# A change to a kernel

A Trainium2 kernel in raw Bass for eight cores. Each change is traced through the code before it is run; then its result is given, and at the end why.

## The inputs

From the reference program:

~~~python
kernel_name = 'mk_seq_postln_d1_jaxref_r4_c762b7'
~~~

The reference program's inputs, by name, type and shape, before any split over the cores:

~~~text
L0_attn_x: float32 [2, 2048, 256]
L0_attn_ln1_g: float32 [256]
L0_attn_ln1_b: float32 [256]
L0_attn_Wq: float32 [256, 1024]
L0_attn_Wk: float32 [256, 1024]
L0_attn_Wv: float32 [256, 1024]
L0_attn_Wo: float32 [1024, 256]
L0_attn_ln2_g: float32 [256]
L0_attn_ln2_b: float32 [256]
L0_attn_Wf1: float32 [256, 1024]
L0_attn_Wf2: float32 [1024, 256]
L0_ffn_q_w: float32 [256, 256]
L0_ffn_q_b: float32 [256]
L0_ffn_k_w: float32 [256, 128]
L0_ffn_k_b: float32 [128]
L0_ffn_v_w: float32 [256, 128]
L0_ffn_v_b: float32 [128]
L0_ffn_o_w: float32 [256, 256]
L0_ffn_o_b: float32 [256]
L0_ffn_router_w: float32 [256, 8]
L0_ffn_router_b: float32 [8]
L0_ffn_w1: float32 [8, 256, 512]
L0_ffn_b1: float32 [8, 512]
L0_ffn_w2: float32 [8, 512, 256]
L0_ffn_b2: float32 [8, 256]
~~~

## The kernel

This version passes the check below. Parts that the changes do not touch are left out, as marked.

~~~python
from contextlib import ExitStack
import concourse.bass as bass
from concourse import mybir
F32 = mybir.dt.float32
BF16 = mybir.dt.bfloat16
U32 = mybir.dt.uint32
F32R = mybir.dt.float32r
ACT = mybir.ActivationFunctionType
ALU = mybir.AluOpType
AX = mybir.AxisListType
P = 128
B, T, D = 2, 2048, 256
ST = 512
NT = ST // P
STEPS = T // ST
CORES = B * STEPS
DC = D // P
H = 16
DH = 64
PAIRS = H // 2
DF = 1024
FC = DF // P
LAT = D // 2
KPH = LAT // H
VW = KPH + 1
PARTS = 2
E = 8
EF = 2 * D
# ... lines 29 to 38 left out
        self.sem, self.n = sem, 0
# ... lines 40 to 42 left out
def linear_attention_stage(nc, a, scratch, x3_own):
    ctx = ExitStack()
    with ctx:
        def sb(name, shape, dt=F32):
            return ctx.enter_context(nc.sbuf_tensor(name, shape, dt))
        def bank(name):
            return ctx.enter_context(nc.psum_tensor(name, [P, 512], F32))
        def sem(name):
            return ctx.enter_context(nc.semaphore(name))
        wk, wq, wv = (sb(n, [P, 2, DC, H * DH], F32R) for n in ("wk", "wq", "wv"))
        wf1 = sb("wf1", [P, 2, DC, DF], F32R)
        wf2 = sb("wf2", [P, 2, FC, D], F32R)
        wo = sb("wo", [P, PAIRS, D])
        qw, kw, vw = (sb(n, [P, DC, LAT]) for n in ("qw", "kw", "vw"))
        ln1g, ln1b, ln2g, ln2b = (sb(n, [P, DC]) for n in ("ln1g", "ln1b", "ln2g", "ln2b"))
        qb, kb = sb("qb", [LAT, 1]), sb("kb", [LAT, 1])
        vb = sb("vb", [P, LAT])
# ... lines 60 to 63 left out
        x_norm = sb("x_norm", [P, NT, D])
        x = sb("x", [P, NT, D])
        xn = sb("xn", [P, NT, D])
        feat_parts = sb("feat_parts", [P, 2, DC, ST], F32R)
# ... lines 68 to 75 left out
        ex = sb("ex", [P, 2, ST])
        feat = ex
        qT = sb("qT", [P, PAIRS, ST])
        kT = sb("kT", [P, PAIRS, ST])
        work = sb("work", [P, 8, ST])
# ... lines 81 to 89 left out
        feat2_parts = sb("feat2_parts", [P, 2, DC, ST], F32R)
        hidden_parts = sb("hidden_parts", [P, 2, 2, ST], F32R)
        vt = sb("vt", [P, H, DH + 1])
        den = sb("den", [P, 2, 2, 4])
        state = sb("state", [P, PAIRS, 2, DH + 1])
        x1 = sb("x1", [P, NT, D])
        y = x1
        x3 = sb("x3", [P, NT, D])
        parts = [sb("parts", [P, PARTS, ST], F32R)[:, :, :], qT[:, 0:PARTS, :].bitcast(F32R)]
# ... lines 99 to 111 left out
        w_ld = sem("w_ld")
# ... lines 113 to 144 left out
        FFN = [bank[:, 0:D] for bank in (NUM[0], NUM[1], U, TR)]
# ... lines 146 to 154 left out
        def _(sp):
# ... lines 156 to 159 left out
            sp.dma_start(wo[:, :, :], by_chunk(a["L0_attn_Wo"])).then_inc(w_ld, 16)
            for dst, name in ((kw, "L0_ffn_k_w"), (vw, "L0_ffn_v_w")):
                sp.dma_start(dst[:, :, :], by_chunk(a[name])).then_inc(w_ld, 16)
            q_cols = by_chunk(a["L0_ffn_q_w"]).rearrange("p c (h d) -> p c h d", h=H)
            for c in range(DC):
                sp.dma_start(qw[:, c, :].rearrange("p (h d) -> p h d", h=H), q_cols[:, c, :, 0:KPH]).then_inc(w_ld, 16)
            def store_values(g):
                sp.wait_ge(v2_taken, g + 1)
                sp.dma_start(scratch["v"][:, g * NT:(g + 1) * NT, :], vst[:, :, :]).then_inc(v_stored, 16)
            sp.wait_ge(ones_made, 1)
            minus_ones = hidden_parts[:, :, :, :].rearrange("p a b s -> p (a b s)").bitcast(F32)
            sp.dma_start(scratch["k"][:, STACKED, :, :], minus_ones).then_inc(ones_stored, 16)
            sp.dma_start(scratch["q"][:, STACKED, :, :], minus_ones[:, 0:ST]).then_inc(ones_stored, 16)
            for g in range(STEPS + 1):
# ... lines 174 to 176 left out
                for j in range(STACKED):
                    if g < STEPS:
                        sp.dma_start(scratch["k"][:, j, :, g * ST:(g + 1) * ST], parts[0][:, K_ROWS[j], :].bitcast(F32)).then_inc(parts_stored, 16)
                    else:
                        sp.dma_start(scratch["q"][:, j, :, :], parts[1][:, Q_ROWS[j], :].bitcast(F32)).then_inc(parts_stored, 16)
# ... lines 182 to 186 left out
        def _(pool):
# ... lines 188 to 206 left out
            def split_late(i, w, name):
                src = by_chunk(a[name])
                n = w.shape[2] // 2
                for half in range(2):
                    rows = slice(half * n, half * n + n)
                    stage = x3[:, :, :].rearrange("p t d -> p (t d)").rearrange("p (c k) -> p c k", c=n)
                    pool.dma_start(stage, src[:, rows, :]).then_inc(late_ld, 16)
                    loaded.n += 16
                    pool.wait_ge(late_ld, loaded.n)
                    for k in range(2):
                        part = (slice(None), slice(k * 512, k * 512 + 512)) if n == 1 else (slice(2 * k, 2 * k + 2), slice(None))
                        high, low = (w[:, m, rows, :][:, part[0], part[1]] for m in range(2))
                        pool.tensor_copy(high, stage[:, part[0], part[1]]).then_inc(late_split[i], 1)
                        pool.wait_ge(late_split[i], 4 * half + 2 * k + 1)
                        pool.tensor_tensor(low, stage[:, part[0], part[1]], high, ALU.subtract).then_inc(late_split[i], 1)
# ... lines 222 to 228 left out
            def body(g, first, last):
# ... lines 230 to 239 left out
                root1(1, slice(0, NT - 1), 2 * g + 1)
                root1(1, slice(NT - 1, NT), 2 * g + 2)
# ... lines 242 to 250 left out
            root1(2, slice(0, NT - 1), STEPS)
            root1(2, slice(NT - 1, NT), STEPS + 1)
        W_ALL = 16 * 5
        @block.vector
        def _(v):
            own = Steps(dve)
            def split_input(i, half):
                w = (wk, wq)[i]
                cols = slice(512 * half, 512 * half + 512)
                v.wait_ge(in_ld[i], 16)
                for c in range(DC):
                    v.tensor_copy(w[:, 0, c, cols], staged(i)[:, c, cols]).then_inc(in_split[i], 1)
                v.wait_ge(in_split[i], 4 * half + 2)
                for c in range(DC):
                    v.tensor_tensor(w[:, 1, c, cols], staged(i)[:, c, cols], w[:, 0, c, cols],
                                    ALU.subtract).then_inc(in_split[i], 1)
            def split_feat(g, c):
# ... lines 268 to 272 left out
                v.tensor_tensor(feat_parts[:, 1, c, :], feat[:, c, :], feat_parts[:, 0, c, :], ALU.subtract).then_inc(feat_split, 1)
# ... lines 274 to 281 left out
            def normalise(k, g, src, dst):
                v.wait_ge(rstd_ready[k], g + 1)
                for t in range(NT):
                    v.tensor_scalar(dst[:, t, :], src(t), meanvar[:, t, 0:1], rstd[:, t:t + 1],
                                    ALU.subtract, ALU.mult).then_inc(norm_ready[k], 1)
            def statistics1(k, tiles, source, counts):
# ... lines 288 to 294 left out
                cols = slice(tiles[0], tiles[-1] + 1)
                v.tensor_scalar(var_eps1[:, cols], meanvar1[:, cols, 1], EPS_LN, None, ALU.add).then_inc(var_ready[k], 1)
            def residual_statistics(g, tiles):
                statistics1(1, tiles, u_taken, lambda t: g * U_USES + (3 * t + 3 if t < NT - 1 else U_USES))
            def normalise1(k, tiles, done):
                v.wait_ge(rstd_ready[k], done)
                for t in tiles:
                    v.tensor_scalar(x3[:, t, :], y_tile(t), meanvar1[:, t, 0:1], rstd1[:, t:t + 1],
                                    ALU.subtract, ALU.mult).then_inc(norm_ready[k], 1)
# ... lines 304 to 315 left out
            def update(g, ch, half, use):
                v.wait_ge(u_full, g * U_USES + use + 1)
                pairs = slice(4 * half, 4 * half + 4)
                for o in range(2):
                    rows = slice(o * DH, (o + 1) * DH)
                    add = v.tensor_tensor(state[rows, pairs, o, :], state[rows, pairs, o, :],
                                          U[rows, 0:4 * (DH + 1)].rearrange("p (i w) -> p i w", i=4), ALU.add)
# ... lines 323 to 337 left out
            def residual(g, ch, use):
# ... lines 339 to 341 left out
                v.tensor_tensor(x1[:, ch, :], U[:, 0:D], x[:, ch, :], ALU.add).then_inc(u_taken, 1)
            def next_values(g):
# ... lines 344 to 346 left out
                v.tensor_tensor(vst[:, :, :], V2[:, :].rearrange("p (t n) -> p t n", t=NT),
                                vb[:, :].rearrange("p (o n) -> p o n", o=1).broadcast_to([P, NT, LAT]), ALU.add).then_inc(v2_taken, 1)
            def split_first(g):
# ... lines 350 to 352 left out
                place = g // STEPS
                own.mark(v.tensor_copy(parts[place][:, 0, :], proj[:, place, :]))
            def split_others(g):
                place = g // STEPS
                v.wait_ge(dve, own.n)
                v.tensor_tensor(parts[place][:, 1, :], proj[:, place, :], parts[place][:, 0, :],
                                ALU.subtract).then_inc(parts_ready, 1)
# ... lines 360 to 368 left out
            def split_feat2(g):
                for c in range(DC):
# ... lines 371 to 373 left out
                    v.tensor_tensor(feat2_parts[:, 1, c, :], feat2[:, c, :], feat2_parts[:, 0, c, :],
                                    ALU.subtract).then_inc(feat2_split, 1)
            def split_hidden(g, j):
# ... lines 377 to 384 left out
                v.tensor_tensor(low, gelu[j % 3], high,
                                ALU.subtract).then_inc(hidden_split, 1)
# ... lines 387 to 505 left out
        def _(s):
# ... lines 507 to 509 left out
            s.dma_start(qb[:, :], a["L0_ffn_q_b"].rearrange("(h e d) -> h e d", h=H, e=2)[:, 0, :]
# ... lines 511 to 513 left out
            s.dma_start(vb[:, :], a["L0_ffn_v_b"].rearrange("(o n) -> o n", o=1).broadcast_to([P, LAT])).then_inc(small_ld, 16)
# ... lines 515 to 599 left out
        def _(pe):
# ... lines 601 to 654 left out
            def turn_keys(g, ch, half):
                if ch:
                    pe.wait_ge(o_taken, g * 8 + 2 * ch - 1 + half)
                elif half:
                    pe.wait_ge(keys_taken, g * 8 + 1)
                elif g:
                    pe.wait_ge(ffn_taken, g * NT)
                turn([kT[:, 4 * half + i, ch * P:(ch + 1) * P] for i in range(4)], keys_turned)
            def scores(g, ch, half):
# ... lines 664 to 667 left out
                for i in range(4):
                    pair = 4 * half + i
                    for o in range(2):
                        rows = slice(o * DH, (o + 1) * DH)
                        last = pe.matmul(KQ[o][:, i * P:(i + 1) * P], kT[rows, pair, ch * P:(ch + 1) * P],
                                         qT[rows, pair, ch * P:(ch + 1) * P], start=True, stop=True)
# ... lines 674 to 688 left out
            def output_pair(g, ch, half, i):
                n = 2 * ch + half
                if i == 0:
                    if n:
                        pe.wait_ge(o_ready, g * 8 + n)
                    elif g:
# ... lines 695 to 711 left out
            def turn_outputs(g, ch, half):
# ... lines 713 to 718 left out
                elif ch < NT - 1:
# ... lines 720 to 724 left out
            def attention_out(g, ch, use):
                free_update_bank(g, use)
                if g == 0 and ch == 0:
                    pe.wait_ge(w_ld, W_ALL)
                pe.wait_ge(o_taken, g * 8 + 2 * ch + 2)
                project(U[:, 0:D], lambda c: oT[:, c, :], lambda c: wo[:, c, :], u_full, PAIRS)
            def next_values(g):
                pe.wait_ge(norm_taken[2], g * DC + DC)
                for t in range(NT):
                    for c in range(DC):
                        last = pe.matmul(V2[:, t * LAT:(t + 1) * LAT], feat3[:, c, t * P:(t + 1) * P], vw[:, c, :],
# ... lines 736 to 744 left out
            def body(g, first, last):
# ... lines 746 to 783 left out
                state_update(g, NT - 1, 1, 3 * NT - 2)
                turn_outputs(g, NT - 1, 1)
                if not first:
                    next_keys(g - 1, g * 8 + 8)
                attention_out(g, NT - 1, 3 * NT - 1)
                if not last:
                    pe.wait_ge(v_taken, g * 8 + 8)
                    if not first:
                        pe.wait_ge(proj_taken, g)
                    for n in range(K_EARLY):
                        key_projection(g + 1, n)
                for c in range(DC):
                    turn_norm(1, g, c, x3)
                if last:
                    next_values(g - 1)
                if not last:
                    for n in range(K_EARLY, PAIRS):
                        key_projection(g + 1, n)
                def hidden(j):
                    if j == 0:
                        pe.wait_ge(feat2_split, g * DC + DC)
                        if first:
                            pe.wait_ge(late_split[1], 8)
                            pe.wait_ge(late_split[2], 8)
                    if j >= 4:
                        pe.wait_ge(hidden_ready, g * FC + j - 3)
                    elif last:
                        pe.wait_ge(proj_taken, g)
                        if j == 3:
                            pe.wait_ge(v2_taken, g)
                    else:
                        pe.wait_ge(k_phi, (g + 1) * PAIRS + PAIRS - 3 + j)
                    split_project(HIDDEN_BANKS[j % 4][:, :], lambda i, c: wf1[:, i, c, j * P:(j + 1) * P],
                                  lambda i, c: feat2_parts[:, i, c, :], hidden_full)
                def hidden_out(j):
                    pe.wait_ge(hidden_split, g * FC + j + 1)
                    if j == 0:
                        pe.wait_ge(o_ready, g * 8 + 8)
                        pe.wait_ge(u_taken, g * U_USES + U_USES)
                        pe.wait_ge(norm_taken[1], g * DC + DC)
                    for t in range(NT):
                        for k, (h, w) in enumerate(((0, 0), (0, 1), (1, 0))):
                            last_mm = pe.matmul(FFN[t], hidden_parts[:, j % 2, h, t * P:(t + 1) * P], wf2[:, w, j, :],
                                                start=(j == 0 and k == 0), stop=(j == FC - 1 and k == 2))
                        if j == FC - 1:
                            last_mm.then_inc(ffn_full, 1)
                    if j < FC - 1:
                        last_mm.then_inc(hidden_used, 1)
                for j in range(4):
                    hidden(j)
                for j in range(4, FC):
                    hidden_out(j - 4)
                    hidden(j)
                for j in range(FC - 4, FC):
                    hidden_out(j)
                    if j >= FC - 3 and j < FC - 1 and not last:
                        query_projection(g + 1, j - FC + 3)
            pe.wait_ge(made, 3)
            for c in range(DC):
                turn_norm(0, 0, c, xn)
            for n in range(PAIRS):
                if n % 4 == 0:
                    pe.wait_ge(in_split[0], n + 4)
                key_projection(0, n)
            pe.wait_ge(in_split[1], 8)
            pe.wait_ge(set_up, 2)
            for g in range(STEPS):
                body(g, g == 0, g == STEPS - 1)
            for c in range(DC):
                turn_norm(2, STEPS - 1, c, x3)
            pe.wait_ge(own_added, STEPS)
            for c in range(DC):
                turn_norm(3, 0, c, x3_own)
            next_keys(STEPS - 1, STEPS * 8)
            own_queries()
            next_values(STEPS - 1)
KEY_TILES = T // P
RG = 32
GROUPS = P // RG
UNITS = 2 * NT
# ... lines 864 to 877 stand in the diff
    turns = max(h - 1, 0) + (1 if h and u >= TURNED_AFTER else 0)
    sums = max(h - 3, 0) + (1 if h >= 3 and u >= SUMMED_AFTER else 0)
    return h * UNITS + u + turns + sums
def turn_slot(h):
    return raw_slot(h + 1, TURNED_AFTER) - 1 if h < H - 1 else raw_slot(H - 1, UNITS - 1) + 1
def sum_slot(h):
    return raw_slot(h + 3, SUMMED_AFTER) - 1 if h < H - 3 else turn_slot(H - 1) + 1 + h - (H - 3)
class ExpertConstants:
    def __init__(self, nc, ctx):
        def sb(name, shape, dt=F32):
            return ctx.enter_context(nc.sbuf_tensor(name, shape, dt))
        self.ow, self.rw = sb("ow", [P, D]), sb("rw", [P, DC, E])
        self.ob, self.b1 = sb("ob", [P, DC]), sb("b1", [P, E, EC])
        self.rb, self.b2 = sb("rb", [P, NT, E]), sb("b2", [E, D])
        self.ident = sb("c_ident", [P, P])
        self.iota_i, self.iota = sb("iota_i", [P, E], mybir.dt.int32), sb("iota", [P, E])
        self.minus_half = sb("c_minus_half", [P, 1])
        self.ao = sb("ao", [LAT, ST])
        self.ld = ctx.enter_context(nc.semaphore("c_ld"))
        self.made = ctx.enter_context(nc.semaphore("c_made"))
        self.LD = 16 * (5 + NT)
def load_expert_constants(sp, a, ec):
    sp.dma_start(ec.ow[:, :], a["L0_ffn_o_w"][0:LAT, :]).then_inc(ec.ld, 16)
    sp.dma_start(ec.rw[:, :, :], a["L0_ffn_router_w"].rearrange("(c p) e -> p c e", p=P)).then_inc(ec.ld, 16)
    sp.dma_start(ec.b2[:, :], a["L0_ffn_b2"]).then_inc(ec.ld, 16)
    sp.dma_start(ec.ob[:, :], a["L0_ffn_o_b"].rearrange("(c p) -> p c", p=P),
                 allow_slow_non_contiguous=True).then_inc(ec.ld, 16)
    sp.dma_start(ec.b1[:, :, :], a["L0_ffn_b1"].rearrange("e (j p) -> p e j", p=P),
                 allow_slow_non_contiguous=True).then_inc(ec.ld, 16)
    for t in range(NT):
        sp.dma_start(ec.rb[:, t, :], a["L0_ffn_router_b"].rearrange("(o n) -> o n", o=1).broadcast_to([P, E])).then_inc(ec.ld, 16)
def make_expert_constants(pool, ec):
    pool.iota(ec.iota_i[:, :], pattern=[[1, E]], base=0, channel_multiplier=0).then_inc(ec.made, 1)
    pool.wait_ge(ec.made, 3)
    pool.tensor_copy(ec.iota[:, :], ec.iota_i[:, :]).then_inc(ec.made, 1)
    pool.memset(ec.minus_half[:, :], -0.5).then_inc(ec.made, 1)
    pool.wait_ge(ec.made, 5)
    pool.wait_ge(ec.ld, ec.LD)
def softmax_attention_stage(nc, a, scratch, w1, w2, ec):
    ctx = ExitStack()
    with ctx:
        def sb(name, shape, dt=F32):
            return ctx.enter_context(nc.sbuf_tensor(name, shape, dt))
        def ps(name, shape, dt=F32):
            return ctx.enter_context(nc.psum_tensor(name, shape, dt))
# ... lines 923 to 940 stand in the diff
        AV = ps("av", [P, 512])
# ... lines 942 to 969 stand in the diff
                    for i in range(2):
# ... lines 971 to 999 stand in the diff
            pool.affine_select(out=ec.ident[:, :], in_=ec.ident[:, :], compare_op=ALU.not_equal, fill=1.0, base=0,
                               pattern=[[-1, P]], channel_multiplier=1).then_inc(ec.made, 1)
            pool.wait_ge(v_set, 1)
            pool.wait_ge(v_ld, 16)
            pool.tensor_copy(v_all[:, :, :, 0:KPH].rearrange("p c h d -> p (c h) d"),
                             v_in.rearrange("p c (h d) -> p (c h) d", d=KPH)).then_inc(v_set, 1)
            pool.memset(pick[:, :], 0.0).then_inc(picked, 1)
            for q in range(PARTIALS):
                pool.wait_ge(picked, q + 1)
                pool.affine_select(out=pick[:, :], in_=pick[:, :], compare_op=ALU.not_equal, fill=1.0, base=-q * VM,
# ... lines 1010 to 1021 stand in the diff
                    pool.wait_ge(shift_ld[h % 2], h // 2 * SHIFT_LD)
                high, low = (top_rows[:, h % 2, i, :] for i in range(2))
                pool.tensor_copy(high, top[:, h % 2, :]).then_inc(rows_high, 1)
                pool.wait_ge(rows_high, h + 1)
                pool.tensor_tensor(low, top[:, h % 2, :], high, ALU.subtract).then_inc(rows_ready, 1)
# ... lines 1027 to 1039 stand in the diff
                n = raw_slot(h, u)
                v.wait_ge(slot_full, n + 1)
                v.tensor_reduce(tops[:, h % 2, half, tile:tile + 1], S1[n % 2][:, :], axis=AX.X, op=ALU.max).then_inc(slot_taken, 1)
            def take_rows(h):
                n = turn_slot(h)
                if h >= 2:
                    v.wait_ge(rows_ready, h - 1)
                v.wait_ge(slot_full, n + 1)
                v.tensor_reduce(top[:, h % 2, :], S1[n % 2][0:NT, 0:2 * P].rearrange("t (f s) -> t s f", f=2),
                                axis=AX.X, op=ALU.max).then_inc(slot_taken, 1)
            def take_sums(h):
                n = sum_slot(h)
                v.wait_ge(slot_full, n + 1)
                v.tensor_copy(sums[:, h, :, :], S1[n % 2][:, 0:NT * VW].rearrange("p (t w) -> p t w", t=NT)).then_inc(slot_taken, 1)
            def weigh_outputs(heads, count, done):
                v.wait_ge(slot_taken, sum_slot(heads.stop - 1) + 1)
                v.reciprocal(shares[:, heads, :, :], sums[:, heads, :, KPH:VW]).then_inc(shares_ready, 1)
                v.wait_ge(shares_ready, done)
                v.tensor_tensor(ao_rows[:, :, heads, :].rearrange("p t h d -> p h t d"), sums[:, heads, :, 0:KPH],
                                shares[:, heads, :, :].broadcast_to([P, count, NT, KPH]), ALU.mult).then_inc(ao_ready, 1)
            for h in range(H):
                for u in range(UNITS):
                    if h and u == TURNED_AFTER:
                        take_rows(h - 1)
                    if h >= 3 and u == SUMMED_AFTER:
                        take_sums(h - 3)
                    maxima(h, u)
# ... lines 1067 to 1073 stand in the diff
            v.wait_ge(ao_turned, 1)
            v.tensor_copy(ec.ao[:, :], AO_TURNED[:, :]).then_inc(av_clear, 1)
            v.wait_ge(av_clear, 2)
        @block.scalar
        def _(s):
            def take_output(h):
                s.wait_ge(av_quad, (h + 1) * QUADS)
                if h >= 2:
                    s.wait_ge(slot_full, sum_slot(h - 2) + 1)
# ... lines 1083 to 1088 stand in the diff
                if r % KEY_TILES == 2 and r >= KEY_TILES:
                    take_output(r // KEY_TILES - 1)
            take_output(H - 1)
        @block.tensor
        def _(pe):
            def free_slot(n):
                if n >= 2:
                    pe.wait_ge(slot_taken, n - 1)
                return S1[n % 2]
            def raw(h, u):
                tile, half = divmod(u, 2)
                if u == 0:
                    pe.wait_ge(stack_ld[h], STACK_LD)
                into = free_slot(raw_slot(h, u))
                for part in range(2):
# ... lines 1104 to 1110 stand in the diff
                into = free_slot(turn_slot(h))
                if h == 0:
                    pe.wait_ge(ec.made, 2)
                for half in range(2):
                    last = pe.transpose(into[0:NT, half * P:(half + 1) * P], tops[:, h % 2, half, :], ec.ident[:, :])
                last.then_inc(slot_full, 1)
            def sum_parts(h):
                pe.wait_ge(av_taken, h + 1)
                into = free_slot(sum_slot(h))
                if h == 0:
                    pe.wait_ge(picked, PARTIALS + 1)
                for t in range(NT):
                    last = pe.matmul(into[:, t * VW:(t + 1) * VW], av_out[:, h % 2, t * P:(t + 1) * P], pick[:, :],
                                     start=True, stop=True)
                last.then_inc(slot_full, 1)
            def ahead(i):
                h, u = divmod(i, UNITS)
                if h < H:
                    raw(h, u)
                if 1 <= h <= H and u == TURNED_AFTER - 1:
                    turn_tops(h - 1)
                if 3 <= h <= H + 1 and u == SUMMED_AFTER - 1:
                    sum_parts(h - 3)
            def shifted(r):
# ... lines 1135 to 1147 stand in the diff
                if k == 0:
                    pe.wait_ge(av_clear, 1)
                    pe.wait_ge(v_set, 2)
                if quad == 0 and h:
                    pe.wait_ge(av_taken, h)
# ... lines 1153 to 1159 stand in the diff
                ahead(i)
            shifted(0)
            shifted(1)
            for k in range(H * QUADS):
                at = k * PARTIALS
                shifted(at + 2)
                ahead(LEAD + 2 * k)
                shifted(at + 3)
                if k:
                    weigh(k - 1)
                shifted(at + 4)
                ahead(LEAD + 2 * k + 1)
                shifted(at + 5)
            weigh(H * QUADS - 1)
            sum_parts(H - 1)
            pe.wait_ge(ao_ready, 2)
            for t in range(NT):
                last = pe.transpose(AO_TURNED[:, t * P:(t + 1) * P], ao_rows[:, t, :, :].rearrange("p h d -> p (h d)"), ec.ident[:, :])
            last.then_inc(ao_turned, 1)
def experts_stage(nc, scratch, ec, x3, w1, w2, out):
    ctx = ExitStack()
    with ctx:
        def sb(name, shape, dt=F32):
            return ctx.enter_context(nc.sbuf_tensor(name, shape, dt))
        def bank(name):
            return ctx.enter_context(nc.psum_tensor(name, [P, 512], F32))
        def sem(name):
            return ctx.enter_context(nc.semaphore(name))
        ow, rw, ob, b1, rb, b2 = ec.ow, ec.rw, ec.ob, ec.b1, ec.rb, ec.b2
        ident, iota, minus_half = ec.ident, ec.iota, ec.minus_half
        aoT = ec.ao
        moe, res = sb("moe", [P, NT, D]), sb("res", [P, NT, D])
        mlaT = sb("mlaT", [P, DC, ST])
        mla_parts = sb("mla_parts", [P, 2, DC, ST], F32R)
        logits = sb("logits", [P, NT, E])
        probs = sb("probs", [P, NT, E])
        small = sb("small", [P, NT])
        weight_sum = sb("weight_sum", [P, NT])
        best = sb("best", [P, NT, 8])
        best_at = sb("best_at", [P, NT, 8], U32)
        at_f = sb("at_f", [P, NT, 2])
        weight = sb("weight", [P, NT, 2])
        chosen = sb("chosen", [P, 2, NT, E])
        comb = sb("comb", [P, NT, E])
        combT = sb("combT", [E, ST])
        gelu = sb("gelu", [P, 2, ST])
        h1 = sb("h1", [P, 2, 2, EC, ST], F32R)
        stats = sb("c_stats", [P, NT, 6])
        meanvar = sb("c_meanvar", [P, NT, 2])
        var_eps, rstd = sb("c_var_eps", [P, NT]), sb("c_rstd", [P, NT])
        A = [bank("h1_0"), bank("h1_1")]
        H2 = [bank(f"h2_{t}") for t in range(NT)]
        R, CT = bank("router"), bank("comb_ps")
        out_stored = sem("out_stored")
        acc_full, acc_taken = sem("c_acc_full"), sem("c_acc_taken")
        mla_split = sem("mla_split")
        h1_split = sem("h1_split")
        h2_full, h2_taken = sem("h2_full"), sem("h2_taken")
        logits_full, logits_ready, exp_ready, comb_ready = (sem(n) for n in ("logits_full", "logits_ready", "c_exp", "comb_ready"))
        combT_full, combT_ready = sem("combT_full"), sem("combT_ready")
        var_ready, rstd_ready, res_ready = sem("c_var"), sem("c_rstd_ready"), sem("res_ready")
        dve = sem("c_dve")
        A_USES, H2_USES = DC + E * EC, (E + 1) * NT
        BIAS_AT = 3
        def h2_use(e):
            return NT * (BIAS_AT if e is None else e + (e >= BIAS_AT))
        PRODUCTS = ((0, 0), (0, 1), (1, 0))
        block = ctx.enter_context(nc.Block())
        @block.gpsimd
        def _(pool):
            for t in range(NT):
                pool.wait_ge(var_ready, t + 1)
                pool.tensor_tensor(rstd[:, t:t + 1], var_eps[:, t:t + 1], minus_half[:, :], ALU.pow).then_inc(rstd_ready, 1)
        @block.sync
        def _(sp):
            outs = out.rearrange("(n p) d -> p n d", p=P)
            for t in range(NT):
                sp.wait_ge(res_ready, t + 1)
                sp.dma_start(outs[:, t, :], res[:, t, :]).then_inc(out_stored, 16)
            sp.wait_ge(out_stored, 16 * NT)
        @block.vector
        def _(v):
            own = Steps(dve)
            def step(instruction):
                own.mark(instruction)
                v.wait_ge(dve, own.n)
            def by_expert(column):
                return column.rearrange("p (t o) -> p t o", o=1).broadcast_to([P, NT, E])
            def split(high, low, src, done):
                step(v.tensor_copy(high, src))
                v.tensor_tensor(low, src, high, ALU.subtract).then_inc(done, 1)
            def split_mla():
                for c in range(DC):
                    v.wait_ge(acc_taken, c + 1)
                    split(mla_parts[:, 0, c, :], mla_parts[:, 1, c, :], mlaT[:, c, :], mla_split)
            def split_hidden(e, j):
                v.wait_ge(acc_taken, DC + e * EC + j + 1)
# ... lines 1257 to 1259 left out
            def route():
                v.wait_ge(logits_full, 1)
                step(v.tensor_tensor(logits[:, :, :], R[:, 0:NT * E].rearrange("p (t e) -> p t e", t=NT), rb[:, :, :], ALU.add))
                step(v.tensor_reduce(small[:, :], logits[:, :, :], axis=AX.X, op=ALU.max))
                v.tensor_tensor(logits[:, :, :], logits[:, :, :], by_expert(small[:, :]), ALU.subtract).then_inc(logits_ready, 1)
# ... lines 1265 to 1291 left out
            def combine_tile(e, t):
# ... lines 1293 to 1296 left out
                if e is None:
                    i = v.tensor_tensor(moe[:, t, :], H2[t][:, 0:D], moe[:, t, :], ALU.add)
                elif e == 0:
                    i = v.tensor_scalar(moe[:, t, :], H2[t][:, 0:D], comb[:, t, 0:1], None, ALU.mult)
                else:
                    i = v.scalar_tensor_tensor(moe[:, t, :], H2[t][:, 0:D], comb[:, t, e:e + 1], moe[:, t, :],
# ... lines 1303 to 1314 left out
            def normalise(t):
                v.wait_ge(rstd_ready, t + 1)
                v.tensor_scalar(res[:, t, :], res[:, t, :], meanvar[:, t, 0:1], rstd[:, t:t + 1],
                                ALU.subtract, ALU.mult).then_inc(res_ready, 1)
# ... lines 1319 to 1321 left out
            for e in range(E):
                for j in range(EC):
                    split_hidden(e, j)
                if e == BIAS_AT - 1:
                    v.wait_ge(combT_full, 1)
                    v.tensor_copy(combT[:, :], CT[0:E, :]).then_inc(combT_ready, 1)
# ... lines 1328 to 1332 left out
            for t in range(NT):
                combine_tile(E - 1, t)
# ... lines 1335 to 1339 left out
        def _(s):
# ... lines 1341 to 1345 left out
            for e in range(E):
# ... lines 1347 to 1353 left out
        def _(pe):
            def front():
# ... lines 1356 to 1358 left out
                for t in range(NT):
                    for c in range(DC):
                        last = pe.matmul(R[:, t * E:(t + 1) * E], mlaT[:, c, t * P:(t + 1) * P], rw[:, c, :],
# ... lines 1362 to 1376 left out
            def turn_weights():
                pe.wait_ge(comb_ready, 1)
                for t in range(NT):
                    last = pe.transpose(CT[0:E, t * P:(t + 1) * P], comb[:, t, :], ident[:, :])
                last.then_inc(combT_full, 1)
            def second_biases():
                pe.wait_ge(combT_ready, 1)
                for t in range(NT):
                    free_h2(h2_use(None) + t)
                    pe.matmul(H2[t][:, 0:D], combT[:, t * P:(t + 1) * P], b2[:, :], start=True, stop=True).then_inc(h2_full, 1)
            def expert_out(e):
                pe.wait_ge(h1_split, (e + 1) * EC)
                for t in range(NT):
                    free_h2(h2_use(e) + t)
                    for j in range(EC):
                        for i, (h, w) in enumerate(PRODUCTS):
                            last = pe.matmul(H2[t][:, 0:D], h1[:, e % 2, h, j, t * P:(t + 1) * P],
                                             w2[:, e, j // 2, w, (j % 2) * D:(j % 2 + 1) * D],
# ... lines 1395 to 1398 left out
            for e in range(1, E):
# ... lines 1400 to 1405 left out
            expert_out(E - 1)
def post_ln_block(nc, a, out):
    scratch = {
        "k": nc.dram_tensor("k_parts", [H, STACKED + 1, KPH, T], F32).ap(),
        "v": nc.dram_tensor("v_scratch", [P, T // P, LAT], F32).ap(),
        "q": nc.dram_tensor("q_parts", [H, STACKED + 1, KPH, ST], F32).ap(),
    }
    with nc.sbuf_tensor("x3_own", [P, NT, D], F32) as x3_own:
        linear_attention_stage(nc, a, scratch, x3_own)
        with (
            nc.sbuf_tensor("w1", [P, E, DC, 2, EF], F32R) as w1,
            nc.sbuf_tensor("w2", [P, E, 2, 2, EF], F32R) as w2,
            ExitStack() as small,
        ):
            ec = ExpertConstants(nc, small)
            softmax_attention_stage(nc, a, scratch, w1, w2, ec)
            experts_stage(nc, scratch, ec, x3_own, w1, w2, out)
# ... lines 1423 to 1425 left out
def kernel(**inputs):
# ... lines 1427 to 1433 left out
    aps["L0_attn_x"] = nc.dram_tensor("in_x", [T, D], F32, kind="ExternalInput").ap()
    aps["own_step"] = nc.dram_tensor("in_own_step", [P, STEPS], F32, kind="ExternalInput").ap()
    out = nc.dram_tensor("out", [ST, D], F32, kind="ExternalOutput").ap()
# ... lines 1437 to 1439 left out
    for core in range(CORES):
        batch, step = divmod(core, STEPS)
# ... lines 1442 to 1445 left out
    return np.concatenate([r.results[core]["out"] for core in range(CORES)]).reshape(B, T, D)
~~~

## The check

Each version is built for the chip and then run in the instruction-level simulator with its race detector on. The run must end, and the outputs must be finite and agree with the reference within bounds. A version can fail by a data race, a semaphore race, a deadlock, NaN or inf, wrong values, a read of memory that it has not written, or a refusal by the build. The simulator fills memory that was never written with NaN and refuses most reads of bytes that still belong to an earlier tile.

## Change 1, to the kernel above

~~~diff
--- before.py
+++ after.py
@@ -864,14 +864,16 @@
 VM = 32
 PARTIALS = P // VM
 QUADS = KEY_TILES // PARTIALS
-SETS = 4
+SETS = 3
 FOUR = 4
-PT = 10
+PT = 8
+W_SLOTS = 3
+W_PER_HEAD = 3
 SHIFT_BANKS = 3
 K_ROWS, Q_ROWS = (0, 1, 0), (0, 0, 1)
 STACKED = len(K_ROWS)
 RAW_ROWS = STACKED * KPH
-LEAD = UNITS + 6
+LEAD = UNITS + 4
 TURNED_AFTER = 2
 SUMMED_AFTER = 6
 def raw_slot(h, u):
@@ -923,18 +925,18 @@
         def sem(name):
             return ctx.enter_context(nc.semaphore(name))
         qs = sb("qs", [P, SETS, ST], F32R)
-        ks = sb("ks", [P, SETS, ST], F32R)
+        ks = sb("ks", [P, SETS, T], F32R)
         v_all = sb("v_all", [P, KEY_TILES, H, VW])
-        w_in = sb("w_in", [P, 2, FOUR, 512])
-        v_in = w_in[:, 1, :, :].rearrange("p i (c n) -> p (i c) n", n=LAT)
+        w_in = sb("w_in", [P, W_SLOTS, 512])
         pt = sb("pt", [P, PT, ST])
+        v_in = pt[:, PT - FOUR:PT, :].rearrange("p i (c n) -> p (i c) n", n=LAT)
         tops = sb("tops", [P, 2, 2, NT])
         top = sb("top", [NT, 2, P])
         top_rows = sb("top_rows", [NT, 2, 2, P], F32R)
         av_out = sb("av_out", [P, 2, ST])
         pick = sb("pick", [P, VW])
         sums = sb("sums", [P, H, NT, VW])
-        ao_rows = w_in[:, (E - 2) % 2, 0, :].rearrange("p (t h d) -> p t h d", t=NT, h=H)
+        ao_rows = w_in[:, 0, :].rearrange("p (t h d) -> p t h d", t=NT, h=H)
         shares = sb("shares", [P, H, NT, 1])
         S1 = [ps(f"raw{i}", [P, 1024]) for i in range(2)]
         S2 = [ps(f"shifted{i}", [P, 512]) for i in range(SHIFT_BANKS)]
@@ -942,28 +944,32 @@
         AO_TURNED = S2[0]
         stack_ld = [sem(f"stack_ld{h}") for h in range(H)]
         shift_ld = [sem(f"shift_ld{i}") for i in range(2)]
-        w_ld = [sem(f"b_w_ld{i}") for i in range(2)]
+        w_ld = [sem(f"b_w_ld{i}") for i in range(W_SLOTS)]
         w_split = sem("w_split")
         picked, av_clear = sem("picked"), sem("av_clear")
         v_ld, v_set = sem("v_ld"), sem("v_set")
+        k_clear = sem("k_clear")
         slot_full, slot_taken = sem("slot_full"), sem("slot_taken")
         rows_high, rows_ready = sem("rows_high"), sem("rows_ready")
         shifted_full, exp_done = sem("shifted_full"), sem("exp_done")
         av_quad, av_taken = sem("av_quad"), sem("av_taken")
         shares_ready, ao_ready, ao_turned = sem("shares_ready"), sem("ao_ready"), sem("ao_turned")
         block = ctx.enter_context(nc.Block())
-        STACK_LD = 16 * 2
+        STACK_LD = 16 * (1 + GROUPS)
         SHIFT_LD = 16 * 2 * GROUPS
-        UNIT_SPLITS = 2 * FOUR
         @block.sync
         def _(sp):
             def load_stack(h):
                 if h >= SETS:
                     sp.wait_ge(shifted_full, (h - SETS + 1) * KEY_TILES)
+                else:
+                    sp.wait_ge(k_clear, h + 1)
                 sp.dma_start(qs[:, h % SETS, :].bitcast(F32), scratch["q"][h].rearrange("j d s -> (j d) s")
                              .rearrange("(o r) s -> o r s", o=1).broadcast_to([GROUPS, RG, ST])).then_inc(stack_ld[h], 16)
-                sp.dma_start(ks[:, h % SETS, :].bitcast(F32), scratch["k"][h].rearrange("j d (g s) -> g (j d) s", g=GROUPS))\
-                  .then_inc(stack_ld[h], 16)
+                for g in range(GROUPS):
+                    cols = slice(g * ST, (g + 1) * ST)
+                    sp.dma_start(ks[g * RG:(g + 1) * RG, h % SETS, cols].bitcast(F32),
+                                 scratch["k"][h].rearrange("j d t -> (j d) t")[:, cols]).then_inc(stack_ld[h], 16)
             def load_shift(h):
                 sp.wait_ge(rows_ready, h + 1)
                 for g in range(GROUPS):
@@ -971,29 +977,38 @@
                         row = g * RG + RAW_ROWS + i
                         sp.dma_start(qs[row:row + 1, h % SETS, :].rearrange("o (t s) -> o t s", s=P).bitcast(F32),
                                      top_rows[:, h % 2, i, :].bitcast(F32)).then_inc(shift_ld[h % 2], 16)
-            def load_weights(e):
-                if e >= 2:
-                    sp.wait_ge(w_split, (e - 1) * UNIT_SPLITS)
-                elif e == 1:
-                    sp.wait_ge(v_set, 2)
-                sp.dma_start(w_in[:, e % 2, 0:2, :], a["L0_ffn_w1"][e].rearrange("(c p) n -> p c n", p=P)).then_inc(w_ld[e % 2], 16)
-                sp.dma_start(w_in[:, e % 2, 2:4, :].rearrange("p i (j d) -> p (i j) d", d=D),
-                             a["L0_ffn_w2"][e].rearrange("(j p) d -> p j d", p=P)).then_inc(w_ld[e % 2], 16)
+            def load_weights(n):
+                if n >= W_SLOTS:
+                    sp.wait_ge(w_split, (n - W_SLOTS + 1) * 2)
+                e, u = divmod(n, FOUR)
+                place = w_in[:, n % W_SLOTS, :]
+                if u < 2:
+                    sp.dma_start(place, a["L0_ffn_w1"][e][u * P:(u + 1) * P, :]).then_inc(w_ld[n % W_SLOTS], 16)
+                else:
+                    sp.dma_start(place.rearrange("p (j d) -> p j d", d=D),
+                                 a["L0_ffn_w2"][e].rearrange("(j p) d -> p j d", p=P)[:, 2 * (u - 2):2 * (u - 1), :]).then_inc(w_ld[n % W_SLOTS], 16)
             load_stack(0)
+            sp.wait_ge(stack_ld[0], STACK_LD)
+            load_stack(1)
             sp.dma_start(v_in, scratch["v"]).then_inc(v_ld, 16)
-            for h in range(1, SETS):
+            for h in range(2, SETS):
                 load_stack(h)
-            load_weights(0)
+            for n in range(W_SLOTS):
+                load_weights(n)
             load_expert_constants(sp, a, ec)
-            load_weights(1)
+            n = W_SLOTS
             for h in range(H):
                 load_shift(h)
                 if h + SETS - 1 < H and h:
                     load_stack(h + SETS - 1)
-                if h >= 2 and h % 2 == 0 and h // 2 + 1 < E:
-                    load_weights(h // 2 + 1)
+                while n < min(E * FOUR, W_PER_HEAD * (h + 1) - 1):
+                    load_weights(n)
+                    n += 1
         @block.gpsimd
         def _(pool):
+            for i in range(1, SETS):
+                pool.wait_ge(k_clear, i)
+                pool.memset(ks[:, i, :].bitcast(F32), 0.0).then_inc(k_clear, 1)
             pool.memset(v_all[:, :, :, :], 1.0).then_inc(v_set, 1)
             pool.memset(ec.ident[:, :], 0.0).then_inc(ec.made, 1)
             pool.wait_ge(ec.made, 1)
@@ -1010,12 +1025,11 @@
                                    pattern=[[-1, VW]], channel_multiplier=1).then_inc(picked, 1)
             def split_weights(n):
                 e, u = divmod(n, FOUR)
-                if u == 0:
-                    pool.wait_ge(w_ld[e % 2], 32 * (e // 2 + 1))
+                pool.wait_ge(w_ld[n % W_SLOTS], 16 * (n // W_SLOTS + 1))
                 w = w1[:, e, u, :, :] if u < 2 else w2[:, e, u - 2, :, :]
-                pool.tensor_copy(w[:, 0, :], w_in[:, e % 2, u, :]).then_inc(w_split, 1)
+                pool.tensor_copy(w[:, 0, :], w_in[:, n % W_SLOTS, :]).then_inc(w_split, 1)
                 pool.wait_ge(w_split, n * 2 + 1)
-                pool.tensor_tensor(w[:, 1, :], w_in[:, e % 2, u, :], w[:, 0, :], ALU.subtract).then_inc(w_split, 1)
+                pool.tensor_tensor(w[:, 1, :], w_in[:, n % W_SLOTS, :], w[:, 0, :], ALU.subtract).then_inc(w_split, 1)
             def split_tops(h):
                 pool.wait_ge(slot_taken, turn_slot(h) + 1)
                 if h >= 2:
@@ -1027,13 +1041,14 @@
             done = 0
             for h in range(H):
                 split_tops(h)
-                upto = min(E * FOUR, (h + 1) * E * FOUR // (H - 1))
+                upto = min(E * FOUR, W_PER_HEAD * (h + 1))
                 for n in range(done, upto):
                     split_weights(n)
                 done = upto
             make_expert_constants(pool, ec)
         @block.vector
         def _(v):
+            v.memset(ks[:, 0, :].bitcast(F32), 0.0).then_inc(k_clear, 1)
             v.memset(AV[:, :], 0.0).then_inc(av_clear, 1)
             def maxima(h, u):
                 tile, half = divmod(u, 2)
@@ -1067,7 +1082,7 @@
             take_rows(H - 1)
             take_sums(H - 3)
             take_sums(H - 2)
-            v.wait_ge(w_split, (E - 1) * UNIT_SPLITS)
+            v.wait_ge(w_split, E * FOUR * 2)
             weigh_outputs(slice(0, H - 1), H - 1, 1)
             take_sums(H - 1)
             weigh_outputs(slice(H - 1, H), 1, 2)
@@ -1083,6 +1098,8 @@
                 s.activation(av_out[:, h % 2, :], AV[:, :], ACT.Copy).then_inc(av_taken, 1)
             for r in range(H * KEY_TILES):
                 s.wait_ge(shifted_full, r + 1)
+                if r == PT - FOUR:
+                    s.wait_ge(v_set, 2)
                 if r >= PT:
                     s.wait_ge(av_quad, (r - PT) // PARTIALS + 1)
                 s.activation(pt[:, r % PT, :], S2[r % SHIFT_BANKS][:, :], ACT.Exp, scale=KPH ** -0.5).then_inc(exp_done, 1)
@@ -1104,7 +1121,7 @@
                     g = 2 * half + part
                     rows = slice(g * RG, g * RG + RAW_ROWS)
                     last = pe.matmul(into[:, part * 512:(part + 1) * 512], qs[rows, h % SETS, tile * P:(tile + 1) * P],
-                                     ks[rows, h % SETS, :], start=True, stop=True)
+                                     ks[rows, h % SETS, g * ST:(g + 1) * ST], start=True, stop=True)
                 last.then_inc(slot_full, 1)
             def turn_tops(h):
                 pe.wait_ge(slot_taken, raw_slot(h, UNITS - 1) + 1)
@@ -1135,13 +1152,11 @@
                 if r >= H * KEY_TILES:
                     return
                 h, c = divmod(r, KEY_TILES)
-                i, g = divmod(c, GROUPS)
                 if c == 0:
                     pe.wait_ge(shift_ld[h % 2], (h // 2 + 1) * SHIFT_LD)
                 if r >= SHIFT_BANKS:
                     pe.wait_ge(exp_done, r - SHIFT_BANKS + 1)
-                rows = slice(g * RG, g * RG + RAW_ROWS + 2)
-                pe.matmul(S2[r % SHIFT_BANKS][:, :], ks[rows, h % SETS, i * P:(i + 1) * P], qs[rows, h % SETS, :],
+                pe.matmul(S2[r % SHIFT_BANKS][:, :], ks[:, h % SETS, c * P:(c + 1) * P], qs[:, h % SETS, :],
                           start=True, stop=True).then_inc(shifted_full, 1)
             def weigh(k):
                 h, quad = divmod(k, QUADS)
@@ -1153,7 +1168,7 @@
                 for q in range(PARTIALS):
                     r = k * PARTIALS + q
                     pe.wait_ge(exp_done, r + 1)
-                    last = pe.matmul(AV[q * VM:q * VM + VW, :], v_all[:, q * (T // GROUPS // P) + quad, h, :],
+                    last = pe.matmul(AV[q * VM:q * VM + VW, :], v_all[:, quad * PARTIALS + q, h, :],
                                      pt[:, r % PT, :], start=(quad == 0), stop=(quad == QUADS - 1))
                 last.then_inc(av_quad, 1)
             for i in range(LEAD):
~~~

### Trace

1. Hunks in order.
 - Constants: SETS 4→3, PT 10→8, W_SLOTS=3, W_PER_HEAD=3, LEAD UNITS+4 = 12.
 - Tensors: `ks` becomes [P,3,2048], `w_in` [P,3,512], `v_in` a view of `pt` slots 4..7, `ao_rows` = `w_in[:,0,:]`.
 - Semaphores: three `w_ld`, new `k_clear`, STACK_LD = 80.
 - `load_stack`: k_clear wait, four diagonal block DMAs.
 - `load_weights(n)`: one unit per call. The sp loop has new counts.
 - Pool: memsets of ks sets 1 and 2. `split_weights` waits per unit and `upto` = 3(h+1).
 - Vector: memset of ks set 0, w_split wait of 64.
 - Scalar: v_set wait at r = 4.
 - PE: raw reads block g; shifted contracts 128 rows; weigh takes v chunk `quad * PARTIALS + q`.

2. Space. Before, qs+ks+v_all+w_in+pt = 8192+8192+9216+16384+20480 = 62464 bytes. After, 6144+24576+9216+6144+16384 = 62464 bytes. The total is unchanged, so the build cannot run out where it did not before. Two more semaphores leave this stage near forty, against the 256 on the core, of which some are reserved.

3. Who writes the off-diagonal blocks of ks? Vector: `v.memset(ks[:, 0, :]...).then_inc(k_clear, 1)` gives 1. Pool waits for 1, clears set 1 (2), waits for 2, clears set 2 (3). sp waits for h+1 before stack h, h = 0..2. Each value has one possible source. Later stacks (h = 3 reuses set 0) rewrite only the diagonals, and no instruction touches the zeros. For h >= 3 the wait `shifted_full, (h - SETS + 1) * KEY_TILES` is 16 for h = 3, which is all of head 0. This closes.

4. Does the 128-row contraction change values? For chunk c, only rows of group c//4 are nonzero in ks. The rows used before were 26 (RAW_ROWS 24 + 2); now rows 26..31 of the group join. Both operands there come from section STACKED of the scratch tensors, written from `minus_ones`, and `load_stack` loads all 32 rows. Whatever fills the six rows is left out. If they are -1 on both sides, each score gains 6, the same for every key, and the division by the sum cancels it. Uninitialised rows do not arise, since all 8 rows of the section are stored.

5. Key order. Shifted now takes columns c*128, which is key tile c. weigh with k = 1, q = 2 handles r = 6, tile 6, and reads v_all chunk 1*4+2 = 6. The last, quad 3 and q 3, is 15. They agree. raw with half 1, part 1 reads rows 96..119 and columns 1536..2047, the diagonal block of g = 3. STACK_LD: one qs DMA and four ks DMAs, 16*5 = 80, on one semaphore per head.

6. v_in over pt slots 4..7. 4*512 = 2048 = 16*128, so the view fits. The DMA fills it, pool copies after `v_ld` 16 and raises v_set to 2; scalar waits for 2 at r = 4, the first write into slot 4. Slots 0..3 are disjoint. pt reuse: exp r = 8 waits av_quad 1. PE issues weigh(0) at k = 1 after shifted(7), which needs exp_done 5; exp 4 needs no av_quad. No cycle here. For larger k, shifted(4k+3) needs exp 4k+1, which needs av_quad k-1, whose weigh(k-2) was already issued in the previous trip. This closes.

7. Three sets and LEAD 12. raw(3, 0) is i = 24, issued at k = 6. stack 3 needs shifted_full 16; PE has by then issued shifted up to r = 26. sp issues stack 3 at its h = 1, after load_shift(1), which needs rows_ready 2. turn_tops(1) runs at i = 17, at k = 2. No cycle from PE order by itself.

8. Slot reuse of w_in. Load n waits `(n - W_SLOTS + 1) * 2`: load 3 waits 2, both instructions of unit 0. Unit n waits `w_ld[n % 3]` at 16*(n//3+1): unit 3 waits for 32 on w_ld[0]. The data in the slots is guarded. ao_rows is written only after w_split 64, when all 32 units have been read.

9. Do sp and pool agree about when units are loaded? sp before the loop issues units 0, 1, 2 and sets n = 3.
 - sp h = 0: load_shift(0) waits rows_ready 1. Bound min(32, 3*1-1) = 2, nothing loaded.
 - sp h = 1: load_shift(1) waits rows_ready 2, then load_stack(3). Bound 3*2-1 = 5, so units 3 and 4 are loaded and n = 5.
 - sp h = 2: load_shift(2) first, `sp.wait_ge(rows_ready, h + 1)` = 3. Only then bound 8, units 5, 6, 7.
 
 Pool:
 - h = 0: split_tops(0) gives rows_ready 1, then units 0, 1, 2.
 - h = 1: split_tops(1) gives rows_ready 2; `upto = min(E * FOUR, W_PER_HEAD * (h + 1))` = 6, so units 3, 4, 5.
 - h = 2: split_tops(2) gives rows_ready 3.

10. Unit 5 on pool. `pool.wait_ge(w_ld[n % W_SLOTS], 16 * (n // W_SLOTS + 1))` is w_ld[2] >= 32. Load 2 gave 16. The other 16 can come only from load 5, which sp issues in its h = 2 trip behind rows_ready >= 3. rows_ready has one source, the last line of split_tops, once per head, and split_tops(2) is behind unit 5 in pool's own program. sp waits for pool and pool waits for sp.

11. Can anything break that cycle? load_weights is called only by sp: three calls before the loop, the rest in the while. The while bound at h = 1 is 5, so `while n < 5` stops with unit 5 unissued. rows_high is another semaphore. Unit 5's index is 5 % 3 = 2, and neither load 3 (w_ld[0]) nor load 4 (w_ld[1]) raises w_ld[2]. No timing changes this. Afterwards PE also stops: shifted for head 2 waits on shift_ld[0] for its second SHIFT_LD, which load_shift(2) never sends.

12. Is another failure met earlier? Up to head 1, the new accesses are the memsets, the stacks, v_in and units 0..4, all ordered by steps 3, 6 and 8. load_shift writes rows 24 and 25 of each group after raw has finished that head, and raw reads only 24 rows per group.

13. Weighing. The certain fault is the cycle between sp's `rows_ready` 3 and pool's `w_ld[2]` 32, reached in the softmax stage at head 2 on every schedule. No race, NaN or refusal was found before it, and wrong values could not be seen because the run does not finish. The forecast is a deadlock.

Verdict before the run: it deadlocks (chance of passing: 3 in 100).

### Result

The version deadlocked.

~~~text
DeadlockException: Deadlock detected!
simulate(): machine quiescent with 15 timeline(s) still parked — deadlock:
  Core 0: SP waits for PL, PL waits for SP.
  Core 0: SP is stuck at I-5359 (DMACopy, kernel.py:978): rows_ready (Sem206) is 2 and must be >= 3. PL I-5678 (TensorTensor, kernel.py:1040) would add 1, but comes 4 instructions after I-5671, where PL is stuck; 13 more instructions would add to it.
  Core
~~~

## Trying a fix

Step 10 found it: the DMA at kernel.py:978 belongs to load_shift(2), held with rows_ready at 2 of 3, while PL stands at I-5671, likely unit 5's load wait. The message is cut after that. Each trip must load every unit that its head splits, so the bound loses its minus one.

~~~diff
--- before.py
+++ after.py
@@ -1002,5 +1002,5 @@
                 if h + SETS - 1 < H and h:
                     load_stack(h + SETS - 1)
-                while n < min(E * FOUR, W_PER_HEAD * (h + 1) - 1):
+                while n < min(E * FOUR, W_PER_HEAD * (h + 1)):
                     load_weights(n)
                     n += 1
@@ -1187,4 +1187,5 @@
                 shifted(at + 5)
             weigh(H * QUADS - 1)
+            sum_parts(H - 2)
             sum_parts(H - 1)
             pe.wait_ge(ao_ready, 2)
~~~

In trip h the last load, 3h + 2, waits for w_split 6h, reached before rows_ready h + 1, so the cycle is gone. A hidden fault is mended too: with LEAD 12, ahead stops at 139, but sum_parts(14) stands at 141, which LEAD 14 reached. Its call now precedes sum_parts(H - 1), in slot order. Space is unchanged; left-out lines and the 128-row scores remain the risk. Chance of passing: 86 in 100.

The patched version passed the check.

The run passes with both hunks. The first cures the cycle; `sum_parts(H - 2)` was not tested alone, and no chip was used. `sum_parts(14)` now follows `weigh(63)`, where LEAD 14 placed it before. "In trip h the last load, 3h + 2" holds for h = 1 to 9: trip 0 loads nothing, trip 10 ends at unit 31. "Each trip must load" is too strong, since earlier loading also serves.

## Why change 1 failed

The rule comes from the waits in the code: an increment that one engine waits for may not stand behind a wait that the same engine satisfies only later in its own program. Where that engine has satisfied the wait earlier, as with `rows_ready` 2 before units 3 and 4, the order is sound. Before the change, experts 0 and 1 were loaded before the loop and each later expert as a whole, so the loads stayed ahead of Pool's `upto`.

The second rule is that a call tied to an index needs a loop that reaches it, or a call of its own after the loop. With LEAD 12 the vector's `take_sums(H - 1)` would lack one slot_full (not run alone).

A chip would hang too: the code's waits are unsatisfiable, a cause of hangs that the Trainium skill's page on debugging hangs lists.

The trace in hindsight. The forecast was right. Steps 9 to 11 decided it, and they hold. Step 6 has one slip: `shifted(4k+3)` waits for exp_done 4k+1, which is exp r = 4k and not exp 4k+1; both need av_quad k-1, so its conclusion stands.

An omission remains: step 7 tested LEAD 12 only at k = 2 and k = 6. At k = 63 the last call is `ahead(139)`, so `sum_parts(14)` was not issued. The trace left this second fault unnamed; the patched version calls `sum_parts(H - 2)` after the loop.

Step 4 rested on left-out contents of `minus_ones`. The deadlock does not settle that doubt, but the patched version, with the same 128-row contraction, meets the value check in the simulator.

To carry over. When one engine's loads and another's consumption are both paced per head, compare the running totals of each trip against the waits between them. When a lead is shortened, recount the final index of the loop, so that every call that hangs on an index is still reached.
